# A change to a kernel

A Trainium2 kernel in raw Bass. Each change is traced through the code before it is run; then its result is given, and at the end why.

## The inputs

From the reference program:

~~~python
kernel_name = 'mk_macaron_d2_jaxref_r8_0972d0'
~~~

The reference program's inputs, by name, type and shape:

~~~text
L0_attn_u: float32 [1, 2048, 512]
L0_attn_Lambda_ri: float32 [64, 2]
L0_attn_p_ri: float32 [64, 2]
L0_attn_q_ri: float32 [64, 2]
L0_attn_Vc_ri: float32 [64, 64, 2]
L0_attn_Ct_ri: float32 [1, 64, 2]
L0_attn_Bp: float32 [64, 1]
L0_attn_D: float32 [1]
L0_attn_log_step: float32 [1]
L0_ffn_qweight: int32 [512, 384]
L0_ffn_weight_scale: float32 [512, 1]
L0_ffn_weight_zero_point: float32 [512, 1]
L0_ffn_bias: float32 [512]
L1_attn_Lambda_ri: float32 [64, 2]
L1_attn_p_ri: float32 [64, 2]
L1_attn_q_ri: float32 [64, 2]
L1_attn_Vc_ri: float32 [64, 64, 2]
L1_attn_Ct_ri: float32 [1, 64, 2]
L1_attn_Bp: float32 [64, 1]
L1_attn_D: float32 [1]
L1_attn_log_step: float32 [1]
L1_ffn_W_gate: float32 [1376, 512]
L1_ffn_W_up: float32 [1376, 512]
L1_ffn_W_down: float32 [512, 1376]
~~~

## The kernel

This version passes the check below. Parts that the changes do not touch are left out, as marked.

~~~python
from contextlib import ExitStack
from dataclasses import dataclass
import numpy as np
import concourse.bass as bass
from concourse import mybir
F32 = mybir.dt.float32
F32R = mybir.dt.float32r
I32 = mybir.dt.int32
ALU = mybir.AluOpType
ACT = mybir.ActivationFunctionType
AX = mybir.AxisListType
P = 128
ROWS = 2048
D = 512
F = 1376
NS = 64
EPS = 1e-5
TILES = ROWS // P
KT = D // P
FT = (F + P - 1) // P
CONST_COLUMNS = 5
BLK = 4
STATS_AHEAD, RSTD_AHEAD, NORM_AHEAD, XT_AHEAD, BIAS_AHEAD = 7, 6, 5, 4, 1
LN_SLOTS = 8
SECOND_AT = TILES + 2
XT_SLOTS = 4
EMB_SLOTS = 2
UNITS = 4
UTILES = 8
STEPS = UNITS * FT
PASSES = 2 * FT
WD_RING = 3
HALF_D = D // 2
S4, A22, A11, A12, S2, S1, S3 = range(7)
A21_RAW = S4
RAW_BLOCKS = 4
FIRST_OPERANDS, LAST_OPERANDS = (A11, S3 + 1), (S4, A22 + 1)
B11, B21, B22, T1, T2, T3, T4N = range(7)
M1, M2, M6, M5, M7, M4, M3 = range(1, 8)
C11, U2, T_SUM, U3, C22, C21, C12 = range(1, 8)
READS = 7
HALF = KT // 2
(LAM_R, LAM_I, P_R, P_I, Q_R, Q_I, CT_R, CT_I, LOGSTEP, D_0, D_1) = range(11)
VC0 = 12
BP0 = VC0 + 2 * NS
IDENT, CAUSAL, TWIST_C1, TWIST_S, TWIST_C2 = 0, P, 2 * P, 4 * P, 6 * P
NPLUS = 8 * P
FOLD = NPLUS + 2 * KT
TABCOLS = FOLD + HALF
PARCOLS = BP0 + NS
@dataclass(frozen=True)
class Item:
    kind: str
    layer: int
    tile: int
    number: int
    x_from: tuple
def unit_tile(u, half, r):
    return UTILES * (u % 2) + 2 * r + half
def plan_items():
    items, last, counts = [], {}, {"light": 0, "prep": 0}
    def light(kind, layer, tile):
        n = counts["light"]
        items.append(Item(kind, layer, tile, n, last.get(tile, ("load", 0))))
        last[tile] = ("light", n + 1)
        counts["light"] = n + 1
    def prep(tile):
        items.append(Item("prep", 0, tile, counts["prep"], last[tile]))
        counts["prep"] += 1
    def ffn(u):
        for half in range(2):
            for r in range(BLK):
                last[unit_tile(u, half, r)] = ("ffn", UTILES * u + BLK * half + r + 1)
    for t in range(TILES):
        light("quant", 0, t)
    for t in range(TILES):
        light("conv", 0, t)
    after = {UTILES - 1 + p: (p,) for p in range(UTILES)}
    for t in range(TILES):
        light("quant", 0, t)
        for p in after.get(t, ()):
            prep(p)
    before_units = len(items)
    starts = {0: before_units}
    for t in range(UTILES, TILES):
        prep(t)
    ffn(0)
    starts[1] = len(items)
    for t in range(UTILES):
        light("conv", 1, t)
    for t in range(UTILES):
        prep(t)
    ffn(1)
    starts[2] = len(items)
    for t in range(UTILES, TILES):
        light("conv", 1, t)
    for t in range(UTILES, TILES):
        prep(t)
    starts[3] = len(items)
    return items, before_units, starts
ITEMS, PRE, UNIT_ITEMS = plan_items()
LIGHTS_BEFORE_UNITS = 3 * TILES
EMBEDDED = {0: 0, 1: UTILES, 2: UTILES, 3: 0}
STATS_OF_STEP = {u: {f: [] for f in range(FT)} for u in range(UNITS)}
for _u in range(UNITS - 1):
    for _e in range(EMBEDDED[_u]):
        STATS_OF_STEP[_u][_e].append(UNIT_ITEMS[_u] + _e)
    for _p in range(UTILES):
        _f = 7 + _p // 2 if EMBEDDED[_u] else 1 + _p
        STATS_OF_STEP[_u][_f].append(UNIT_ITEMS[_u] + EMBEDDED[_u] + _p)
PAIR_BEFORE_PASS = {-1: 0, 1: 1, 3: 2, 5: 3}
def pair_items(pair):
    u, s = pair // BLK, pair % BLK
    if u == 0:
        return [n for n in range(PRE) if ITEMS[n].kind == "prep" and ITEMS[n].number // 2 == pair]
    n = UNIT_ITEMS[u - 1] + EMBEDDED[u - 1] + 2 * s
    return [n, n + 1]
def is_light(n):
    return ITEMS[n].kind != "prep"
def tp_bank(n):
    if n < PRE:
        return n % 4
    if is_light(n):
        return 2
    s, i = (ITEMS[n].number % UTILES) // 2, ITEMS[n].number % 2
    return (2 if s % 2 == 0 else 0) + i
def embedded_item(u, e):
    return UNIT_ITEMS[u] + e
def build(nc, x_in, params, qweight, qshift, qrows, qbias, wgu, wdown, cos_in, sin_in, omega_in, table_in, out):
    with ExitStack() as ctx:
        cursor = [(nc.sbuf_base + 255) // 256 * 256]
        def overlay(name, shape, dt, at):
            return nc.alloc_sbuf_tensor_at(name, shape, dt, offset=at)
        def nbytes(shape):
            return (int(np.prod(shape[1:])) * 4 + 31) // 32 * 32
        def sb(name, shape, dt):
            at = cursor[0]
            cursor[0] += nbytes(shape)
            return overlay(name, shape, dt, at), at
        def sem(name):
            return ctx.enter_context(nc.semaphore(name))
        X, _ = sb("x_rows", [P, TILES, D], F32)
# ... lines 143 to 154 left out
        GU, _ = sb("gate_up", [P, 3, D], F32)
        TMP1, tmp1_at = sb("pair_work", [P, 3, D], F32)
        LN, _ = sb("normalised", [P, LN_SLOTS, D], F32)
# ... lines 158 to 165 left out
        silu_warm, _ = sb("silu_of_a_constant", [P, 1], F32)
        assert cursor[0] <= nc.sbuf_usable_end, (cursor[0], nc.sbuf_usable_end)
        Wr = overlay("raw_weights", [P, 2, 2, 7, 2 * P], F32, w_at)
        WDr = overlay("raw_down", [P, WD_RING, 2, D], F32, wd_at)
        saved_w = nc.dram_tensor("saved_weights", (FT, P, 2, 7, 2 * P), F32).ap()
        saved_wd = nc.dram_tensor("saved_down", (FT, P, 2, D), F32).ap()
        m1, u2, u3 = SNAP[:, 0, :], SNAP[:, 1, :], SNAP[:, 2, :]
        g0, u1, g1 = GU[:, 0, :], GU[:, 1, :], GU[:, 2, :]
        XF = [overlay(f"pair_first_{i}", [P, 2, P], F32, at) for i, at in enumerate((snap_at, tmp1_at))]
        XG = [overlay(f"pair_second_{i}", [P, 2, P], F32, at + 1024) for i, at in enumerate((snap_at, tmp1_at))]
        TS = [overlay(f"pair_sums_{i}", [P, 4, 2, P], F32, at + 2048) for i, at in enumerate((snap_at, tmp1_at))]
        XTh = overlay("xt_hi", [P, KT, XT_SLOTS, P], F32R, r_at)
        XTl = overlay("xt_lo", [P, KT, XT_SLOTS, P], F32R, r_at + 4 * KT * XT_SLOTS * P)
        Qh = overlay("dequant_hi", [P, KT, D], F32R, h1_at)
        Ql = overlay("dequant_lo", [P, KT, D], F32R, h1_at + 4 * KT * D)
# ... lines 181 to 183 left out
        TOEh, TOEl = (TOE0h, TOE1h), (TOE0l, TOE1l)
        assert 8 * KT * D + 12 * D <= FT * D * 4
        sc = [op_at]
        def scratch(name, shape, dt=F32):
            t = overlay(name, shape, dt, sc[0])
            sc[0] += nbytes(shape)
            return t
# ... lines 191 to 222 left out
        toe = scratch("toeplitz_f32", [P, 2, D])
        assert sc[0] <= w_at + 4 * 7 * 2 * P
        ONES, HALVES = 0, 1
        front = [ctx.enter_context(nc.psum_tensor(f"front{i}", [P, D], F32)) for i in range(4)]
        acc = [ctx.enter_context(nc.psum_tensor(f"acc{i}", [P, D], F32)) for i in range(BLK)]
        def sum_of(k, product):
            return front[(7 * k + product) % 2]
# ... lines 230 to 240 left out
        x_first_in = [sem("x_in_tiles_0_1"), sem("x_in_tiles_2_3")]
        x_in_sem = {g: sem(f"x_in_{g}") for g in range(1, TILES // BLK)}
        setup_dve = sem("setup_dve")
        setup_pool = sem("setup_pool")
# ... lines 245 to 284 left out
        wd_saved = [sem(f"wd_saved_{i}") for i in range(WD_RING)]
        wd_in = [sem(f"wd_in_{i}") for i in range(WD_RING)]
        w_step = sem("weight_sums")
        w_hi = sem("weight_hi")
        w_ready = sem("weight_ready")
        wd_hi = sem("down_weight_hi")
        wd_ready = sem("down_weight_ready")
        m_ready = sem("product_ready")
        snap_done = sem("snapshot_done")
        front_read = sem("front_read")
        silu_done = sem("silu_done")
        first_made = sem("first_hidden_made")
        h1_made = sem("second_hidden_made")
        hid_hi = sem("hidden_hi_done")
        hid_ready = sem("hidden_ready")
        pass_done = sem("down_pass_done")
        down_ready = sem("down_ready")
        pair_copied = sem("pair_copied")
        pair_hi = sem("pair_hi")
        pair_step = sem("pair_sums_made")
        pair_lo = sem("pair_lo")
        sums_hi = sem("pair_sums_hi")
        sums_lo = sem("pair_sums_lo")
        block = ctx.enter_context(nc.Block())
        x_v = x_in.rearrange("o (t p) d -> p (o t) d", p=P)
        out_v = out.rearrange("o (t p) d -> p (o t) d", p=P)
        LOADS_OF_X = {**{t: x_first_in[t // 2] for t in range(BLK)}, **{t: x_in_sem[t // BLK] for t in range(BLK, TILES)}}
        QUANTS_BEFORE = {0: 0, 2: TILES}
        def x_tile(t):
            return X[:, t:t + 1, :].rearrange("p o d -> p (o d)")
        def wait_rows(eng, n):
            source, count = ITEMS[n].x_from
            if source == "load":
                eng.wait_ge(LOADS_OF_X[ITEMS[n].tile], 16)
            elif source == "light":
                eng.wait_ge(light_updated, count)
            else:
                eng.wait_ge(ffn_updated, count)
        def wait_pass(eng, q):
            if q % FT == FT - 1:
                eng.wait_ge(down_ready, (q // FT + 1) * BLK)
            else:
                eng.wait_ge(pass_done, q // FT * (FT - 1) + q % FT + 1)
        def xt_buffers(n):
            l = ITEMS[n].number
            if n < PRE:
                return XTh[:, :, l % XT_SLOTS, :], XTl[:, :, l % XT_SLOTS, :], XT_SLOTS
            return XEh[:, :, l % EMB_SLOTS, :], XEl[:, :, l % EMB_SLOTS, :], EMB_SLOTS
        def sum_bank(n):
            l = ITEMS[n].number
            if n >= PRE:
                return front[3]
            return acc[l % 2] if l < TILES else acc[(l + 1) % (BLK - 1)]
        def quant_number(n):
            l = ITEMS[n].number
            return l if l < TILES else l - TILES
        def stats_step(dve, n):
            wait_rows(dve, n)
            if n >= LN_SLOTS:
                dve.wait_ge(norm_done, n - LN_SLOTS + 1)
            nc.vector.bn_stats(bnst[:, n % LN_SLOTS, :], x_tile(ITEMS[n].tile)).then_inc(stats_raw, 1)
        def aggregate_step(dve, n):
            dve.wait_ge(stats_raw, n + 1)
            nc.vector.bn_aggr(mv[:, n % LN_SLOTS, :], bnst[:, n % LN_SLOTS, :]).then_inc(stats_ready, 1)
        def rstd_step(pool, n):
            slot = n % LN_SLOTS
            pool.wait_ge(stats_ready, n + 1)
            nc.gpsimd.tensor_tensor(minus_mean[:, slot, :], mv[:, slot, 0:1], consts[:, 2:3], ALU.mult
                                    ).then_inc(mean_negated, 1)
            nc.gpsimd.tensor_tensor(veps[:, slot, :], mv[:, slot, 1:2], consts[:, 0:1], ALU.add).then_inc(eps_added, 1)
            pool.wait_ge(eps_added, n + 1)
            nc.gpsimd.tensor_tensor(rstd[:, slot, :], veps[:, slot, :], consts[:, 1:2], ALU.pow).then_inc(rstd_made, 1)
            pool.wait_ge(rstd_made, n + 1)
            pool.wait_ge(mean_negated, n + 1)
            nc.gpsimd.tensor_tensor(nmr[:, slot, :], minus_mean[:, slot, :], rstd[:, slot, :], ALU.mult
                                    ).then_inc(rstd_ready, 1)
        def norm_step(act, n):
            slot = n % LN_SLOTS
            if n >= LN_SLOTS:
                act.wait_ge(transposed, n - LN_SLOTS + 1)
            act.wait_ge(rstd_ready, n + 1)
            nc.scalar.activation(LN[:, slot, :], x_tile(ITEMS[n].tile), ACT.Identity, bias=nmr[:, slot, :],
                                 scale=rstd[:, slot, :]).then_inc(norm_done, 1)
        def transpose_step(pe, n):
            pe.wait_ge(norm_done, n + 1)
            o = front[tp_bank(n)]
            for j in range(KT):
                last = nc.tensor.transpose(o[:, j * P:(j + 1) * P], LN[:, n % LN_SLOTS, j * P:(j + 1) * P], ident[:])
            last.then_inc(transposed, 1)
        def bank(n):
            return front[tp_bank(n)][:, :].rearrange("p (j r) -> p j r", j=KT)
        def xt_hi_step(act, n):
            hi, _, slots = xt_buffers(n)
            l = ITEMS[n].number
            if l >= slots:
                act.wait_ge(acc_ready, l - slots + 1)
            act.wait_ge(transposed, n + 1)
            nc.scalar.activation(hi, bank(n), ACT.Copy).then_inc(xt_hi_done, 1)
        def xt_lo_step(dve, n):
            hi, lo, _ = xt_buffers(n)
            dve.wait_ge(xt_hi_done, ITEMS[n].number + 1)
            nc.vector.tensor_tensor(lo, bank(n), hi.bitcast(F32), ALU.subtract).then_inc(xt_ready, 1)
        def update_step(dve, n):
            dve.wait_ge(acc_ready, ITEMS[n].number + 1)
            xt = x_tile(ITEMS[n].tile)
            nc.vector.tensor_tensor(xt, sum_bank(n)[:], xt, ALU.add).then_inc(light_updated, 1)
        def operand(t, first, last, s):
            return t[:, first:last, :, s * P:(s + 1) * P]
        def pair_copies(act, pair):
# ... lines 394 to 396 left out
            if pair >= 2:
                act.wait_ge(pair_step, 4 * (pair - 1))
            if pair >= BLK and s == 0:
                act.wait_ge(front_read, READS * FT * (pair // BLK))
            nc.scalar.activation(XF[w][:], bank(a)[:, 0:2, :], ACT.Copy).then_inc(pair_copied, 1)
# ... lines 402 to 421 left out
        def pair_lows(dve, pair):
            s = pair % BLK
            a, b = pair_items(pair)
            nc.vector.tensor_tensor(operand(OPl, B11, B21 + 1, s), bank(a).rearrange("p (h j) r -> p h j r", h=2),
                                    operand(OPh, B11, B21 + 1, s).bitcast(F32), ALU.subtract).then_inc(pair_lo, 1)
            nc.vector.tensor_tensor(operand(OPl, B22, B22 + 1, s), bank(b)[:, 2:4, :].unsqueeze(1),
                                    operand(OPh, B22, B22 + 1, s).bitcast(F32), ALU.subtract).then_inc(pair_lo, 1)
        def sums_hi_step(act, pair):
            act.wait_ge(pair_step, 4 * pair + 4)
            nc.scalar.activation(operand(OPh, T1, T4N + 1, pair % BLK), TS[pair % 2][:], ACT.Copy).then_inc(sums_hi, 1)
        def sums_lo_step(pool, pair, which):
            s, w = pair % BLK, pair % 2
            pool.wait_ge(sums_hi, pair + 1)
            for i in which:
                nc.gpsimd.tensor_tensor(operand(OPl, T1 + i, T1 + i + 1, s), TS[w][:, i:i + 1, :, :],
                                        operand(OPh, T1 + i, T1 + i + 1, s).bitcast(F32), ALU.subtract
                                        ).then_inc(sums_lo, 1)
        def wait_pair_banks(eng, pair):
            eng.wait_ge(pair_lo, 2 * pair + 2)
        def second_of_pair(n):
            return n < PRE and ITEMS[n].kind == "prep" and ITEMS[n].number % 2 == 1
        HI, LO = 0, 1
        def flat(t, k, part, first, last):
            return t[:, k % 2, part, first:last, :].rearrange("p o c -> p (o c)")
        def weight_hi(act, k, first, last):
            if first == A22:
                act.wait_ge(w_in[k % 2], 16 * (k // 2 + 1))
            else:
                act.wait_ge(w_step, 4 * k + 4)
            nc.scalar.activation(flat(W, k, HI, first, last), flat(Wr, k, LO, first, last), ACT.Copy).then_inc(w_hi, 1)
        def weight_hi_raw(act, k):
            weight_hi(act, k, A22, A12 + 1)
        def weight_hi_sums(act, k):
            weight_hi(act, k, S2, S3 + 1)
            weight_hi(act, k, S4, S4 + 1)
        def raw_block(k, i):
            return flat(Wr, k, LO, i, i + 1)
        def weight_sums_a(dve, k):
            dve.wait_ge(w_in[k % 2], 16 * (k // 2 + 1))
            nc.vector.tensor_tensor(raw_block(k, S1), raw_block(k, A21_RAW), raw_block(k, A22), ALU.add).then_inc(w_step, 1)
            nc.vector.tensor_tensor(raw_block(k, S3), raw_block(k, A11), raw_block(k, A21_RAW), ALU.subtract
                                    ).then_inc(w_step, 1)
        def weight_sums_b(dve, k):
            dve.wait_ge(w_step, 4 * k + 2)
            nc.vector.tensor_tensor(raw_block(k, S2), raw_block(k, S1), raw_block(k, A11), ALU.subtract
                                    ).then_inc(w_step, 1)
            dve.wait_ge(w_step, 4 * k + 3)
            nc.vector.tensor_tensor(raw_block(k, S4), raw_block(k, A12), raw_block(k, S2), ALU.subtract
                                    ).then_inc(w_step, 1)
        def weight_lows(dve, k):
            dve.wait_ge(w_step, 4 * k + 4)
            for i, (first, last) in enumerate(((A22, A12 + 1), (S2, S3 + 1), (S4, S4 + 1))):
                dve.wait_ge(w_hi, 3 * k + i + 1)
                nc.vector.tensor_tensor(flat(W, k, LO, first, last), flat(Wr, k, LO, first, last),
                                        flat(W, k, HI, first, last).bitcast(F32), ALU.subtract).then_inc(w_ready, 1)
        def down_weight_hi(act, q):
            act.wait_ge(wd_in[q % WD_RING], 16 * (q // WD_RING + 1))
            nc.scalar.activation(WD[:, q % WD_RING, HI, :], WDr[:, q % WD_RING, LO, :], ACT.Copy).then_inc(wd_hi, 1)
        def down_weight_lo(pool, q):
            pool.wait_ge(wd_hi, q + 1)
            nc.gpsimd.tensor_tensor(WD[:, q % WD_RING, LO, :], WDr[:, q % WD_RING, LO, :],
                                    WD[:, q % WD_RING, HI, :].bitcast(F32), ALU.subtract).then_inc(wd_ready, 1)
        @block.sync
        def _(sp):
            sp.dma_start(par[:], params).then_inc(params_in, 16)
            def load_first_x(h):
                two = slice(2 * h, 2 * h + 2)
                sp.dma_start(X[:, two, :], x_v[:, two, :]).then_inc(x_first_in[h], 16)
            def load_quantised(j):
                sp.dma_start(qraw[:, j, :], qweight[:, j, :]).then_inc(quant_in[j], 16)
# ... lines 492 to 507 left out
            def load_raw(k):
                if k >= 2:
                    sp.wait_ge(m_ready, 7 * (k - 1))
                    sp.wait_ge(w_saved[k % 2], 16 * (k // 2))
                sp.dma_start(Wr[:, k % 2, LO, 0:RAW_BLOCKS, :].rearrange("p o c -> p (o c)"), wgu[:, k, :]
                             ).then_inc(w_in[k % 2], 16)
            def save_weights(k):
                sp.wait_ge(w_ready, 3 * (k + 1))
                sp.dma_start(saved_w[k].rearrange("p h o c -> p (h o c)"),
                             W[:, k % 2].rearrange("p h o c -> p (h o c)").bitcast(F32)).then_inc(w_saved[k % 2], 16)
            def load_raw_down(q):
                if q >= WD_RING:
                    wait_pass(sp, q - WD_RING)
                    sp.wait_ge(wd_saved[q % WD_RING], 16 * (q // WD_RING))
                sp.dma_start(WDr[:, q % WD_RING, LO, :], wdown[:, q, :]).then_inc(wd_in[q % WD_RING], 16)
            def save_down(q):
                sp.wait_ge(wd_ready, q + 1)
                sp.dma_start(saved_wd[q].rearrange("p h c -> p (h c)"),
                             WD[:, q % WD_RING].rearrange("p h c -> p (h c)").bitcast(F32)).then_inc(wd_saved[q % WD_RING], 16)
            def store(u, half, r0, r1):
                sp.wait_ge(ffn_updated, UTILES * u + BLK * half + r1)
                tiles = slice(unit_tile(u, half, r0), unit_tile(u, half, r1 - 1) + 1, 2)
                sp.dma_start(out_v[:, tiles, :], X[:, tiles, :]).then_inc(stored, 16)
# ... lines 531 to 555 left out
        def _(pool):
            TT = nc.gpsimd.tensor_tensor
            values = (EPS, -0.5, -1.0, float(np.e), 2.0)
            for i, value in enumerate(values):
                nc.gpsimd.memset(consts[:, i:i + 1], value).then_inc(const_ready, 1)
            nc.gpsimd.memset(rhs1[:], 0.0).then_inc(const_ready, 1)
            nc.gpsimd.memset(rhs2[:], 0.0).then_inc(const_ready, 1)
            assert len(values) == CONST_COLUMNS
            for i, value in enumerate((1.0, 0.5)):
                nc.gpsimd.memset(spread[:, i, :], value).then_inc(spread_ready, 1)
            pool.wait_ge(const_ready, CONST_COLUMNS + 2)
            minus, euler, two = consts[:, 2:3], consts[:, 3:4], consts[:, 4:5]
            chain = [0]
            def link(ins):
                chain[0] += 1
                ins.then_inc(setup_pool, 1)
                pool.wait_ge(setup_pool, chain[0])
            def col(c):
                return par[:, c:c + 1]
# ... lines 575 to 583 left out
            def dequant_lo(j):
                pool.wait_ge(dequant_hi, j + 1)
                TT(Ql[:, j, :], wq[:, j, :], Qh[:, j, :].bitcast(F32), ALU.subtract).then_inc(dequant_split, 1)
# ... lines 587 to 592 left out
            dequant_lo(2)
            for n in range(XT_SLOTS, RSTD_AHEAD):
                rstd_step(pool, n)
            def bias_step(n):
                pool.wait_ge(norm_done, n + 1)
                nc.gpsimd.tensor_tensor(x_tile(ITEMS[n].tile), x_tile(ITEMS[n].tile), biasB[:], ALU.add
                                        ).then_inc(bias_added, 1)
            NUMERATORS_AT = 1
            def numerators():
                pool.wait_ge(b_ready, 1)
                for a, (ur, ui) in enumerate(((CT_R, CT_I), (Q_R, Q_I))):
                    wide = lambda c: col(c).to_broadcast([P, 2])
                    TT(part[:, 0, :], vec[:, 0, :], wide(ur), ALU.mult)
# ... lines 606 to 609 left out
                    link(TT(num_i[:, a, :], part[:, 2, :], part[:, 3, :], ALU.subtract))
                pool.wait_ge(rstd_ready, NUMERATORS_AT + RSTD_AHEAD + 1)
                for layer in range(2):
                    rows = slice(layer * NS, layer * NS + NS)
# ... lines 614 to 621 left out
            def invert(c):
                cols = slice(c * P, (c + 1) * P)
                pool.wait_ge(den_recip, c + 1)
                TT(Rr[:, cols], den_r[:, cols], tmp[:, cols], ALU.mult).then_inc(inv_den_ready, 1)
                TT(Ri[:, cols], den_i[:, cols], tmp[:, cols], ALU.mult).then_inc(inv_den_ready, 1)
            pool.wait_ge(bias_ready, 1)
            for n in range(BIAS_AHEAD):
                bias_step(n)
            for n in range(PRE):
                if n + RSTD_AHEAD < PRE:
                    rstd_step(pool, n + RSTD_AHEAD)
                if n + BIAS_AHEAD < PRE and ITEMS[n + BIAS_AHEAD].kind == "quant":
                    bias_step(n + BIAS_AHEAD)
                if n == NUMERATORS_AT:
                    numerators()
# ... lines 637 to 641 left out
                for later, which in ((3, (0, 1)), (2, (2, 3))):
                    if n + later < PRE and second_of_pair(n + later):
                        sums_lo_step(pool, ITEMS[n + later].number // 2, which)
                if n == PRE - 3:
                    down_weight_lo(pool, 0)
            def load_split(k, operands, product, arrived):
                if k >= STEPS:
                    return
                f, o = k % FT, slice(*operands)
                pool.wait_ge(m_ready, 7 * (k - 2) + product)
                if k - 2 < FT:
                    pool.wait_ge(w_saved[k % 2], 16 * ((k - 2) // 2 + 1))
                if k < 2 * FT:
                    pool.wait_ge(w_saved[f % 2], 16 * (f // 2 + 1))
                nc.gpsimd.dma_start(W[:, k % 2, :, o, :].rearrange("p h o c -> p h (o c)"),
                                 saved_w[f][:, :, o, :].rearrange("p h o c -> p h (o c)")).then_inc(arrived[k % 2], 16)
            def load_down(q):
                if q >= UNITS * PASSES:
                    return
                f = q % FT
                wait_pass(pool, q - WD_RING)
                if q - WD_RING < FT:
                    pool.wait_ge(wd_saved[q % WD_RING], 16 * ((q - WD_RING) // WD_RING + 1))
                if q < 2 * FT:
                    pool.wait_ge(wd_saved[f % WD_RING], 16 * (f // WD_RING + 1))
                nc.gpsimd.dma_start(WD[:, q % WD_RING].rearrange("p h c -> p (h c)"),
                                    saved_wd[f].rearrange("p h c -> p (h c)")).then_inc(wd_split_in[q % WD_RING], 16)
            def second_hidden(k):
                f, u = k % FT, k // FT
                pool.wait_ge(silu_done, 2 * k + 2)
                pool.wait_ge(front_read, READS * k + C22)
                if u:
                    pool.wait_ge(hid_ready, PASSES * (u - 1) + FT + f + 1)
                TT(H1[:, f, :], g1, u1, ALU.mult).then_inc(h1_made, 1)
            for u in range(UNITS):
                for f in range(FT):
                    k, q = FT * u + f, PASSES * u + f
                    if f:
                        second_hidden(k - 1)
                    for n in STATS_OF_STEP[u].get(f - 1, ()):
                        rstd_step(pool, n)
                    if q + 1 < FT:
# ... lines 684 to 693 left out
                for j in range(-1, FT - 1):
                    load_down(PASSES * u + FT + j + WD_RING)
                    if u + 1 < UNITS and 1 <= j <= 2 * BLK:
                        sums_lo_step(pool, BLK * (u + 1) + (j - 1) // 2, (0, 1) if j % 2 else (2, 3))
        @block.scalar
        def _(act):
            def den_scale():
                act.wait_ge(coef_ready, 1)
                act.wait_ge(omega_in_sem, 16)
                nc.scalar.activation(den_r[:], om[:, 0, :], ACT.Copy, scale=small[:, 1:2]).then_inc(den_scaled, 1)
                nc.scalar.activation(den_i[:], om[:, 2, :], ACT.Copy, scale=small[:, 8:9]).then_inc(den_scaled, 1)
            def den_square():
                act.wait_ge(den_ready, 2)
                nc.scalar.activation(mag[:], den_r[:], ACT.Square).then_inc(den_squared, 1)
                nc.scalar.activation(tmp[:], den_i[:], ACT.Square).then_inc(den_squared, 1)
            def toe_round(layer):
                act.wait_ge(toe_ready, layer + 1)
                nc.scalar.activation(TOEh[layer][:], toe[:, layer, :], ACT.Copy).then_inc(toe_hi, 1)
            def dequant_round(j):
                act.wait_ge(dequant_ready, j + 1)
                nc.scalar.activation(Qh[:, j, :], wq[:, j, :], ACT.Copy).then_inc(dequant_hi, 1)
            act.wait_ge(const_ready, CONST_COLUMNS + 2)
            nc.scalar.activation(silu_warm[:], consts[:, 0:1], ACT.Silu)
            act.wait_ge(rows_spread, 3)
            nc.scalar.activation(biasB[:], acc[1][:], ACT.Copy).then_inc(bias_ready, 1)
            norm_step(act, 0)
            norm_step(act, 1)
            for j in range(KT):
                dequant_round(j)
                xt_hi_step(act, j)
                if j < 2:
                    norm_step(act, j + 2)
            norm_step(act, XT_SLOTS)
            den_scale()
            for n in range(PRE):
                m = n + XT_AHEAD
                if m < PRE and is_light(m):
                    xt_hi_step(act, m)
                elif m < PRE and second_of_pair(m):
                    pair_copies(act, ITEMS[m].number // 2)
                if n + NORM_AHEAD < PRE:
                    norm_step(act, n + NORM_AHEAD)
                if n + 3 < PRE and second_of_pair(n + 3):
                    sums_hi_step(act, ITEMS[n + 3].number // 2)
                if n == 1:
                    den_square()
                if n in (13, SECOND_AT + 6):
                    toe_round(0 if n == 13 else 1)
                if n == PRE - 6:
                    weight_hi_raw(act, 0)
                if n == PRE - 4:
                    weight_hi_sums(act, 0)
                    down_weight_hi(act, 0)
            def snapshot(k):
                act.wait_ge(m_ready, 7 * k + M1)
                nc.scalar.activation(m1, sum_of(k, M1)[:], ACT.Copy).then_inc(snap_done, 1)
            def silu(k, t, read):
                act.wait_ge(front_read, READS * k + read)
                nc.scalar.activation(t, t, ACT.Silu).then_inc(silu_done, 1)
            def hidden_hi(q, src):
                if q >= 2:
                    wait_pass(act, q - 2)
                nc.scalar.activation(Hh[:, q % 2, :], src, ACT.Copy).then_inc(hid_hi, 1)
            def second_hidden_hi(u, j):
                act.wait_ge(h1_made, FT * u + j + 1)
                hidden_hi(PASSES * u + FT + j, H1[:, j, :])
            for u in range(UNITS):
                for f in range(FT):
# ... lines 762 to 766 left out
                    if k + 1 < FT:
                        weight_hi_raw(act, k + 1)
                    for n in STATS_OF_STEP[u].get(f - 1, ()):
                        norm_step(act, n)
                    if k + 1 < FT:
                        weight_hi_sums(act, k + 1)
# ... lines 773 to 780 left out
                for j in range(FT):
                    if u + 1 < UNITS and j in (0, 2, 4, 6):
                        pair_copies(act, BLK * (u + 1) + j // 2)
                    if u + 1 < UNITS and j in (1, 3, 5, 7):
                        sums_hi_step(act, BLK * (u + 1) + j // 2)
                    if j + 1 < FT:
                        second_hidden_hi(u, j + 1)
                    if j == 1:
                        for n in STATS_OF_STEP[u][FT - 1]:
                            norm_step(act, n)
        @block.vector
        def _(dve):
            chain = [0]
            def link(ins):
                chain[0] += 1
                ins.then_inc(setup_dve, 1)
                dve.wait_ge(setup_dve, chain[0])
            V = nc.vector
            def col(c):
                return par[:, c:c + 1]
# ... lines 801 to 808 left out
            def dequantise(j):
                dve.wait_ge(quant_in[j], 16)
                link(V.tensor_scalar(qraw[:, j, :], qraw[:, j, :], qsh[:, 0:1], 63,
                                     ALU.logical_shift_right, ALU.bitwise_and))
                link(V.tensor_tensor(wq[:, j, :], qraw[:, j, :], acc[2][:], ALU.subtract))
                V.tensor_tensor(wq[:, j, :], wq[:, j, :], acc[3][:], ALU.mult).then_inc(dequant_ready, 1)
            def early_stats(n):
                stats_step(dve, n)
                aggregate_step(dve, n)
            early_stats(0)
# ... lines 819 to 834 left out
            xt_lo_step(dve, 3)
            for n in range(XT_SLOTS + 1, STATS_AHEAD):
                early_stats(n)
            def denominators_re():
                dve.wait_ge(den_scaled, 2)
                link(V.scalar_tensor_tensor(out=den_r[:], in0=om[:, 1, :], scalar=nlr, in1=den_r[:],
                                            op0=ALU.mult, op1=ALU.add))
                V.scalar_tensor_tensor(out=den_r[:], in0=om[:, 2, :], scalar=col(LAM_I), in1=den_r[:],
                                       op0=ALU.mult, op1=ALU.add).then_inc(den_ready, 1)
            def denominators_im():
                V.scalar_tensor_tensor(out=den_i[:], in0=om[:, 1, :], scalar=nli, in1=den_i[:],
                                       op0=ALU.mult, op1=ALU.add).then_inc(den_ready, 1)
            def reciprocal(c):
                cols = slice(c * P, (c + 1) * P)
                dve.wait_ge(mag_ready, 1)
                V.reciprocal(tmp[:, cols], mag[:, cols]).then_inc(den_recip, 1)
            def cauchy_sum(a, b, ri):
                return kk[:, :, :, 4 * ri + 2 * a + b]
            plus = [tab[:, NPLUS + ri * KT:NPLUS + (ri + 1) * KT].unsqueeze(2).to_broadcast([P, KT, 2]) for ri in range(2)]
            w = [cm[:, i] for i in range(16)]
            def cmul(o_r, o_i, ar, ai, br, bi):
                V.tensor_tensor(w[12], ar, br, ALU.mult)
                V.tensor_tensor(w[13], ai, bi, ALU.mult)
                V.tensor_tensor(w[14], ar, bi, ALU.mult)
                link(V.tensor_tensor(w[15], ai, br, ALU.mult))
                V.tensor_tensor(o_r, w[12], w[13], ALU.subtract)
                link(V.tensor_tensor(o_i, w[14], w[15], ALU.add))
            def resolvent():
                dve.wait_ge(cauchy_ready, 1)
                dve.wait_ge(tables_in, 16)
                link(V.tensor_copy(kk[:].rearrange("p c l e -> p (c l e)"), acc[2][:, 0:KT * 16]))
                cmul(w[0], w[1], cauchy_sum(1, 1, 0), cauchy_sum(1, 1, 1), plus[0], plus[1])
                link(V.tensor_scalar(w[0], w[0], 1.0, None, ALU.add))
                V.tensor_tensor(w[2], w[0], w[0], ALU.mult)
                link(V.tensor_tensor(w[3], w[1], w[1], ALU.mult))
                link(V.tensor_tensor(w[2], w[2], w[3], ALU.add))
                link(V.reciprocal(w[3], w[2]))
                V.tensor_tensor(w[0], w[0], w[3], ALU.mult)
                link(V.scalar_tensor_tensor(out=w[1], in0=w[1], scalar=-1.0, in1=w[3], op0=ALU.mult, op1=ALU.mult))
            def roots():
                cmul(w[4], w[5], cauchy_sum(0, 1, 0), cauchy_sum(0, 1, 1), cauchy_sum(1, 0, 0), cauchy_sum(1, 0, 1))
                cmul(w[6], w[7], w[4], w[5], plus[0], plus[1])
                cmul(w[8], w[9], w[6], w[7], w[0], w[1])
                V.tensor_tensor(w[10], cauchy_sum(0, 0, 0), w[8], ALU.subtract)
                link(V.tensor_tensor(w[11], cauchy_sum(0, 0, 1), w[9], ALU.subtract))
                V.tensor_scalar(at_r[:], w[10], 2.0 / D, None, ALU.mult)
                link(V.tensor_scalar(at_i[:], w[11], 2.0 / D, None, ALU.mult))
            even, odd = fold[:, 4], fold[:, 5]
            def fold_roots():
                apart = tab[:, FOLD:FOLD + HALF].unsqueeze(2).to_broadcast([P, HALF, 2])
                r, r_, i, i_ = at_r[:, 0:HALF], at_r[:, HALF:KT], at_i[:, 0:HALF], at_i[:, HALF:KT]
                V.tensor_tensor(fold[:, 0], r_, apart, ALU.mult)
                link(V.tensor_tensor(fold[:, 1], i, i_, ALU.subtract))
                V.tensor_tensor(even, r, fold[:, 0], ALU.add)
                V.tensor_tensor(fold[:, 2], fold[:, 1], apart, ALU.mult)
                link(V.tensor_tensor(fold[:, 3], r_, fold[:, 0], ALU.subtract))
                link(V.tensor_tensor(odd, fold[:, 2], fold[:, 3], ALU.add))
            def twist(layer, parts=range(HALF)):
                for c in parts:
                    e, o = even[:, c, layer:layer + 1], odd[:, c, layer:layer + 1]
                    c1, sn, c2 = (tab[:, at + c * P:at + (c + 1) * P] for at in (TWIST_C1, TWIST_S, TWIST_C2))
                    V.tensor_scalar(tw[:, 0, :], sn, o, None, ALU.mult)
                    link(V.tensor_scalar(tw[:, 1, :], c2, o, None, ALU.mult))
                    V.scalar_tensor_tensor(out=A1[:, layer, c, :], in0=c1, scalar=e, in1=tw[:, 0, :],
                                           op0=ALU.mult, op1=ALU.add)
                    last = V.scalar_tensor_tensor(out=A2[:, layer, c, :], in0=sn, scalar=e, in1=tw[:, 1, :],
                                                  op0=ALU.mult, op1=ALU.subtract)
                    if c < HALF - 1:
                        link(last)
                    else:
                        last.then_inc(twisted_ready, 1)
            def strip(layer):
                dve.wait_ge(toeplitz_sum, layer + 1)
                link(V.tensor_copy(toe[:, layer, :], acc[2 + layer][:]))
                link(V.tensor_tensor(toe[:, layer, 0:P], toe[:, layer, 0:P], tab[:, CAUSAL:CAUSAL + P], ALU.mult))
                V.scalar_tensor_tensor(out=toe[:, layer, 0:P], in0=tab[:, IDENT:IDENT + P], scalar=col(D_0 + layer),
                                       in1=toe[:, layer, 0:P], op0=ALU.mult, op1=ALU.add).then_inc(toe_ready, 1)
            def strip_lo(layer):
                dve.wait_ge(toe_hi, layer + 1)
                V.tensor_tensor(TOEl[layer][:], toe[:, layer, :], TOEh[layer][:].bitcast(F32),
                                ALU.subtract).then_inc(toe_split, 1)
            for n in range(PRE):
                if n + STATS_AHEAD < PRE:
                    stats_step(dve, n + STATS_AHEAD)
                if ITEMS[n].kind == "quant":
                    dve.wait_ge(bias_added, quant_number(n) + 1)
                if is_light(n):
                    update_step(dve, n)
                m = n + XT_AHEAD
                if m < PRE and is_light(m):
                    xt_lo_step(dve, m)
                elif m < PRE and second_of_pair(m):
                    pair_sums(dve, ITEMS[m].number // 2)
                    pair_lows(dve, ITEMS[m].number // 2)
                if n + STATS_AHEAD < PRE:
                    aggregate_step(dve, n + STATS_AHEAD)
                if n == 0:
                    denominators_re()
                if n == 1:
                    denominators_im()
                if n in range(3, 3 + KT):
                    reciprocal(n - 3)
                if n == 8:
                    resolvent()
                if n == 9:
                    roots()
                if n == 10:
                    fold_roots()
                    twist(0)
                if n == SECOND_AT:
                    twist(1, (0,))
                if n == SECOND_AT + 2:
                    twist(1, (1,))
                if n in (14, SECOND_AT + 7):
                    strip_lo(0 if n == 14 else 1)
                if n in (13, SECOND_AT + 6):
                    strip(0 if n == 13 else 1)
                if n == PRE - 6:
                    weight_sums_a(dve, 0)
                if n == PRE - 5:
                    weight_sums_b(dve, 0)
                if n == PRE - 3:
                    weight_lows(dve, 0)
            def add(k, product, read, out, other):
                dve.wait_ge(m_ready, 7 * k + product)
                assert read in (C11, U2, T_SUM, U3, C22, C21, C12)
                V.tensor_tensor(out, sum_of(k, product)[:], other, ALU.add).then_inc(front_read, 1)
            def first_gate(k):
                dve.wait_ge(snap_done, k + 1)
                if k:
                    dve.wait_ge(hid_ready, (k - 1) // FT * PASSES + (k - 1) % FT + 1)
                add(k, M2, C11, g0, m1)
            def middle_sums_a(k):
                add(k, M6, U2, u2, m1)
            def middle_sums_b(k):
                dve.wait_ge(front_read, READS * k + U2)
                if k:
                    dve.wait_ge(h1_made, k)
                add(k, M5, T_SUM, g1, u2)
            def middle_sums_c(k):
                add(k, M7, U3, u3, u2)
                dve.wait_ge(front_read, READS * k + T_SUM)
                add(k, M7, C22, u1, g1)
            def first_hidden(k):
                dve.wait_ge(front_read, READS * k + U3)
                add(k, M4, C21, u3, u3)
                dve.wait_ge(front_read, READS * k + C21)
                dve.wait_ge(silu_done, 2 * k + 1)
                V.tensor_tensor(g0, u3, g0, ALU.mult).then_inc(first_made, 1)
            def second_gate(k):
                add(k, M3, C12, g1, g1)
            def hidden_lo(q, src):
                dve.wait_ge(hid_hi, q + 1)
                V.tensor_tensor(Hl[:, q % 2, :], src, Hh[:, q % 2, :].bitcast(F32), ALU.subtract).then_inc(hid_ready, 1)
            def ffn_update(u, half, r):
                dve.wait_ge(down_ready, UTILES * u + BLK * half + r + 1)
                xt = x_tile(unit_tile(u, half, r))
                V.scalar_tensor_tensor(out=xt, in0=acc[r][:], scalar=0.5, in1=xt, op0=ALU.mult, op1=ALU.add
                                       ).then_inc(ffn_updated, 1)
            for u in range(UNITS):
                for f in range(FT):
# ... lines 996 to 1004 left out
                    if k + 1 < FT:
                        weight_lows(dve, k + 1)
                    if f == 0 and u:
                        for r in range(BLK):
                            ffn_update(u - 1, 1, r)
                    if 2 <= f < 2 + EMBEDDED[u]:
                        update_step(dve, embedded_item(u, f - 2))
                    for n in STATS_OF_STEP[u][f]:
                        stats_step(dve, n)
                        aggregate_step(dve, n)
                    if 1 <= f <= EMBEDDED[u]:
# ... lines 1016 to 1023 left out
                for j in range(FT):
                    if u + 1 < UNITS and j in (0, 2, 4, 6):
                        pair_sums(dve, BLK * (u + 1) + j // 2)
                    if u + 1 < UNITS and j in (1, 3, 5, 7):
                        pair_lows(dve, BLK * (u + 1) + j // 2)
                    if j + 1 < FT:
# ... lines 1030 to 1033 left out
        def _(pe):
            T = nc.tensor
# ... lines 1036 to 1040 left out
            pe.wait_ge(ident_in, 16)
            for n in range(XT_AHEAD):
                transpose_step(pe, n)
            def products(n):
# ... lines 1045 to 1047 left out
                for j in range(KT):
                    if it.kind == "quant":
                        wh, wl, lo = Qh[:, j, :], Ql[:, j, :], 0
                        if it.number == 0 and j < KT - 1:
                            pe.wait_ge(dequant_split, j + 1)
                        if it.number == 0 and j == KT - 1:
                            pe.wait_ge(dequant_split_last, 1)
                        if it.number == 1 and j == 0:
                            pe.wait_ge(bias_ready, 1)
                    else:
                        wh, wl, lo = TOEh[it.layer][:, 0:D - j * P], TOEl[it.layer][:, 0:D - j * P], j * P
                    o = o_all[:, lo:D]
# ... lines 1060 to 1063 left out
            def cauchy():
                pe.wait_ge(inv_den_ready, 2 * KT)
                pe.wait_ge(numer_ready, 8)
                for c in range(KT):
                    o = acc[2][:, c * 16:(c + 1) * 16]
                    T.matmul(o, Rr[:, c * P:(c + 1) * P], rhs1[:].rearrange("p l e -> p (l e)"), start=True, stop=False)
                    last = T.matmul(o, Ri[:, c * P:(c + 1) * P], rhs2[:].rearrange("p l e -> p (l e)"),
                                    start=False, stop=True)
                last.then_inc(cauchy_ready, 1)
            def toeplitz(layer):
                pe.wait_ge(twisted_ready, layer + 1)
                pe.wait_ge(waves_in, 32)
                for c in range(HALF):
                    T.matmul(acc[2 + layer][:], A1[:, layer, c, :], cosT[:, c, :], start=(c == 0), stop=False)
                    last = T.matmul(acc[2 + layer][:], A2[:, layer, c, :], sinT[:, c, :], start=False,
                                    stop=(c == HALF - 1))
                last.then_inc(toeplitz_sum, 1)
            for n in range(PRE):
                l = ITEMS[n].number
                if is_light(n):
                    pe.wait_ge(xt_ready, l + 1)
                    if ITEMS[n].kind == "conv":
                        pe.wait_ge(toe_split, ITEMS[n].layer + 1)
                    if 2 <= l < TILES:
                        pe.wait_ge(light_updated, l - 1)
                    if l >= TILES:
                        pe.wait_ge(light_updated, l - 2)
                    products(n)
# ... lines 1092 to 1101 left out
            def down(q, rs):
# ... lines 1103 to 1109 left out
                for r in rs:
                    if f == 0 and half:
                        pe.wait_ge(ffn_updated, UTILES * u + r + 1)
                    elif f == 0 and u:
                        pe.wait_ge(ffn_updated, UTILES * (u - 1) + BLK + r + 1)
                    elif f == 0:
                        pe.wait_ge(light_updated, LIGHTS_BEFORE_UNITS)
# ... lines 1117 to 1125 left out
            def embedded_products(n):
                l = ITEMS[n].number
                pe.wait_ge(xt_ready, l + 1)
                pe.wait_ge(toe_split, ITEMS[n].layer + 1)
                if n in UNIT_ITEMS.values():
                    wait_pair_banks(pe, ITEMS[n - 1].number // 2 - 1)
                pe.wait_ge(light_updated, l)
                products(n)
            def embedded_transposes(n):
                if n in UNIT_ITEMS.values():
                    wait_pair_banks(pe, ITEMS[n - 1].number // 2 - 1)
                else:
                    pe.wait_ge(xt_ready, ITEMS[n].number)
                transpose_step(pe, n)
            def pair_transposes(pair):
# ... lines 1141 to 1153 left out
            ALL = list(range(BLK))
            def product(k, which, a, b):
                o = sum_of(k, which)[:]
                for j in range(2):
                    wh, wl = (W[:, k % 2, part, a, j * P:(j + 1) * P] for part in (HI, LO))
                    xh, xl = OPh[:, b, j, :], OPl[:, b, j, :]
                    T.matmul(o, wh, xh, start=(j == 0), stop=False)
                    T.matmul(o, wh, xl, start=False, stop=False)
                    last = T.matmul(o, wl, xh, start=False, stop=(j == 1))
                last.then_inc(m_ready, 1)
# ... lines 1164 to 1211 left out
def constants():
# ... lines 1213 to 1233 left out
    return {
        "cos_in": f(rows(cos)), "sin_in": f(rows(sin)), "omega_in": f(np.stack([1 - wr, 1 + wr, wi])),
        "table_in": f(table), "qshift": np.tile(np.array([0, 6, 0, 0], np.int32), P // 4).reshape(P, 1),
# ... lines 1237 to 1251 left out
    def blocks(w):
        return np.pad(w.T, ((0, 0), (0, pad))).reshape(KT, P, FT, P).transpose(1, 2, 0, 3)
# ... lines 1254 to 1263 left out
_INS = ["x_in", "params", "qweight", "qshift", "qrows", "qbias", "wgu", "wdown", "cos_in", "sin_in", "omega_in",
        "table_in"]
def kernel(**inputs):
    import concourse.bacc as _bacc
    from concourse.bass_utils import run_bass_kernel_spmd as _run
    nc = _bacc.Bacc("TRN2", target_bir_lowering=False, num_devices=1)
    arrays = layout(inputs)
    args = [nc.dram_tensor(n, arrays[n].shape, mybir.dt.from_np(arrays[n].dtype), kind="ExternalInput").ap()
            for n in _INS]
    args.append(nc.dram_tensor("out", (1, ROWS, D), F32, kind="ExternalOutput").ap())
    build(nc, *args)
    r = _run(nc, [arrays], core_ids=[0])
    return r.results[0]["out"]
~~~

## The check

Each version is built for the chip and then run in the instruction-level simulator with its race detector on. The run must end, and the outputs must be finite and agree with the reference within bounds. A version can fail by a data race, a semaphore race, a deadlock, NaN or inf, wrong values, a read of memory that it has not written, or a refusal by the build. The simulator fills memory that was never written with NaN and refuses most reads of bytes that still belong to an earlier tile. The race detector takes semaphore waits and drains, with what follows from them, as order. Queue order serves between TensorE's matmuls and transposes, except in the row-tile case below; on another engine it does not order a compute instruction's write after an earlier compute instruction's read, whatever the distance. It also counts as data races, when nothing orders them, two engines on one PSUM bank and 32-partition quadrant, reads included; two matmuls from different row tiles of one tiling mode into one bank and quadrant; and two Pool instructions in which different Q7 cores both read or both write the same 16 partitions, the cores being counted from each operand's start partition. A wait on an engine's compute instruction covers its earlier compute instructions. Most reads of SBUF or PSUM bytes last written under another tensor's name are refused, padding included.

## Change 1, to the kernel above

~~~diff
--- before.py
+++ after.py
@@ -20,7 +20,7 @@
 FT = (F + P - 1) // P
 CONST_COLUMNS = 5
 BLK = 4
-STATS_AHEAD, RSTD_AHEAD, NORM_AHEAD, XT_AHEAD, BIAS_AHEAD = 7, 6, 5, 4, 1
+STATS_AHEAD, RSTD_AHEAD, NORM_AHEAD, XT_AHEAD, BIAS_AHEAD = 8, 7, 6, 4, 1
 LN_SLOTS = 8
 SECOND_AT = TILES + 2
 XT_SLOTS = 4
@@ -73,13 +73,19 @@
                 last[unit_tile(u, half, r)] = ("ffn", UTILES * u + BLK * half + r + 1)
     for t in range(TILES):
         light("quant", 0, t)
-    for t in range(TILES):
+    for t in range(UTILES):
         light("conv", 0, t)
-    after = {UTILES - 1 + p: (p,) for p in range(UTILES)}
-    for t in range(TILES):
+    for t in range(UTILES // 2):
         light("quant", 0, t)
-        for p in after.get(t, ()):
-            prep(p)
+        light("conv", 0, UTILES + t)
+    for step in ("q4 c12 p0 q5 p1 c13", "q6 c14 p2 q7 p3 c15", "q8 q9 p4 q10 p5 q11", "q12 p6 q13 p7 q14 q15"):
+        for word in step.split():
+            if word[0] == "p":
+                prep(int(word[1:]))
+            else:
+                light({"q": "quant", "c": "conv"}[word[0]], 0, int(word[1:]))
+    assert all(i.x_from[0] == "load" or n - next(m for m, o in enumerate(items) if o.kind != "prep"
+               and o.number == i.x_from[1] - 1) >= STATS_AHEAD for n, i in enumerate(items))
     before_units = len(items)
     starts = {0: before_units}
     for t in range(UTILES, TILES):
@@ -309,7 +315,6 @@
         x_v = x_in.rearrange("o (t p) d -> p (o t) d", p=P)
         out_v = out.rearrange("o (t p) d -> p (o t) d", p=P)
         LOADS_OF_X = {**{t: x_first_in[t // 2] for t in range(BLK)}, **{t: x_in_sem[t // BLK] for t in range(BLK, TILES)}}
-        QUANTS_BEFORE = {0: 0, 2: TILES}
         def x_tile(t):
             return X[:, t:t + 1, :].rearrange("p o d -> p (o d)")
         def wait_rows(eng, n):
@@ -336,8 +341,7 @@
                 return front[3]
             return acc[l % 2] if l < TILES else acc[(l + 1) % (BLK - 1)]
         def quant_number(n):
-            l = ITEMS[n].number
-            return l if l < TILES else l - TILES
+            return sum(1 for m in range(n) if ITEMS[m].kind == "quant")
         def stats_step(dve, n):
             wait_rows(dve, n)
             if n >= LN_SLOTS:
@@ -725,6 +729,8 @@
                     norm_step(act, j + 2)
             norm_step(act, XT_SLOTS)
             den_scale()
+            for n in range(XT_SLOTS + 1, NORM_AHEAD):
+                norm_step(act, n)
             for n in range(PRE):
                 m = n + XT_AHEAD
                 if m < PRE and is_light(m):
@@ -914,12 +920,12 @@
                 V.tensor_tensor(TOEl[layer][:], toe[:, layer, :], TOEh[layer][:].bitcast(F32),
                                 ALU.subtract).then_inc(toe_split, 1)
             for n in range(PRE):
-                if n + STATS_AHEAD < PRE:
-                    stats_step(dve, n + STATS_AHEAD)
                 if ITEMS[n].kind == "quant":
                     dve.wait_ge(bias_added, quant_number(n) + 1)
                 if is_light(n):
                     update_step(dve, n)
+                if n + STATS_AHEAD < PRE:
+                    stats_step(dve, n + STATS_AHEAD)
                 m = n + XT_AHEAD
                 if m < PRE and is_light(m):
                     xt_lo_step(dve, m)
~~~

### Trace

1. The hunks in order.
   - Constants: STATS/RSTD/NORM_AHEAD become 8/7/6. This moves use of the 8 slots of `bnst`, `mv`, `rstd`, `nmr` and `LN`.
   - `plan_items`: layer-0 convs, second quants and preps are interleaved; an assert is added.
   - `QUANTS_BEFORE` is deleted.
   - `quant_number` becomes a count of earlier quants, used for `bias_added`.
   - ACT: an extra `norm_step` loop follows `den_scale()`.
   - DVE: `stats_step(n + STATS_AHEAD)` moves after `update_step(n)`.

2. The plan by hand.
   - q0-q15 at n=0..15; c0-c7 at 16..23; then q0 24, c8 25, q1 26, c9 27, q2 28, c10 29, q3 30, c11 31.
   - q4 32, c12 33, p0 34, q5 35, p1 36, c13 37, q6 38, c14 39, p2 40, q7 41, p3 42, c15 43.
   - q8 44, q9 45, p4 46, q10 47, p5 48, q11 49, q12 50, p6 51, q13 52, p7 53, q14 54, q15 55.
   - PRE is 56 with 48 lights, so `LIGHTS_BEFORE_UNITS` = 48 holds. Every tile still runs quant, conv, quant, prep.

3. Does the assert hold? The smallest distance is q0 at 24 against c0 at 16, which is 8. Others: q1 26-17=9, q3 30-19=11, q8 44-25=19, q13 52-37=15, q15 55-43=12, p0 34-24=10, p6 51-38=13, p7 53-41=12. All are at least 8, so the module imports.

4. Could DVE wait on its own later update? `stats_step(24)` is issued in iteration 16 and waits `light_updated` >= 17. `update_step(16)` now stands just before it and supplies 17. In general, a producer index of at most n is always issued first. At the old position, distance 8 would have hung; the move cures that.

5. Are 8 slots enough for a lead of 8?
   - Stats n+8 writes `bnst` slot n%8 after `norm_done` >= n+1. Norm n follows `rstd_ready`, hence the Pool reads of `mv`, `minus_mean` and `veps`, hence the aggregate of n. One wait therefore covers the old uses of that slot.
   - ACT issues norm n in iteration n-6, so the wait can be met. Pool's writes for n+7 wait for `stats_ready` n+8, whose stats waited for norm n-1: closed transitively.
   - `LN` for norm n+6 needs `transposed` >= n-1, i.e. item n-2, which lies well behind PE's four-item lead.

6. Prologue counts. DVE early stats run to 7, reading tile 7 behind `x_in_sem[1]`. Pool makes rstd 4, 5, 6. ACT makes norms 0..3, then 4, then the new loop makes exactly 5; iteration 0 then makes 6. Without the loop norm 5 would be skipped, so the count is exact. Norm 5 waits `rstd_ready` 6, produced before Pool's `bias_ready` wait. The last trip makes norm 55 at n=49, stats 55 at n=47 and rstd 55 at n=48.

7. Is there a cycle among the engines?
   - Pool iteration n needs stats n+7 from DVE iteration n-1, now behind update n-1. That update needs the bias of n-1, issued in Pool iteration n-2: no cycle.
   - Norm n+6 needs rstd from Pool iteration n-1.
   - `numerators()` waits for `rstd_ready` 1+7+1=9; rstd 8 is issued just before it, fed by DVE iteration 0, whose update needs bias 0 and products of item 0. `den_square()` in ACT iteration 1 needs DVE iteration 1, which needs bias 1 from Pool iteration 0. It drains. Part of `numerators` is left out.

8. `bias_added`. Pool issues `bias_step` once per quant in item order. For n=24 the count of earlier quants is 16, wait 17; for n=32 it is 20, wait 21; for n=55 it is 31, wait 32. The former formula would have given l-16 with l=25 for q1 at n=26, i.e. 9, one off per conv; the new one is exact. The bias writes X after `norm_done` of that item, which follows the stats read, and the update waits for it.

9. Light-numbered resources. `xt_buffers` and `sum_bank` go by `number`, which stays consecutive in issue order. `xt_hi_step` for m=n+4 waits for `acc_ready` of light l-4, whose index is at most n. `acc[(l+1) % 3]` is reused at l-3, and PE waits `light_updated` >= l-2, which is that count. No printed wait on these assumed the old kinds.

10. Pair banks. Preps sit at (34,36), (40,42), (46,48), (51,53): banks 2/0, 0/2, 2/0, 3/1. The first bank is needed again by item a+4, transposed around iteration a, while the pair is consumed by ACT and DVE in iteration b-4 = a-2. The spacing of 2 equals the old spacing. The PE wait for banks is partly left out, as are `pair_copies`, `pair_sums` and `pair_transposes`. Sums: ACT issues `sums_hi` at b-3, Pool the lows at b-3 and b-2, all after `pair_sums` at b-4. For pair 3 that is 49, 50 and 51, inside the loop.

11. Do earlier pair writes clobber setup scratch at `op_at`? Pair 0 is now handled at iteration 32, formerly 38. The last printed DVE scratch use is `strip_lo(1)` at 25. Its copy waits for transpose 36, which follows norm 36 and stats 36, issued by DVE in iteration 28. A wait on that DVE instruction covers 25, and `toe_hi` had already covered ACT's read of `toe`. Ordered.

12. Does a conv now read TOE0 after it is overwritten? Layer-0 convs run until 43, past the first pair writes at 32. The TOE placement lines are left out. The printed assert gives 8·4·512 + 12·512 = 22528 = 11·512·4 bytes, so the H1 area holds Qh, Ql and three 2048-byte rows. TOE1 is read by embedded convs while H1 is live, so it cannot be in H1; TOE0h and TOE0l fit there. H1 is first written by `second_hidden(0)` inside unit 0, behind product and `front_read` waits, after PE's item 55. Nothing printed clashes.

13. The deleted `QUANTS_BEFORE` has no printed reader, and the changed `quant_number` did not use it. No operand, buffer or PSUM allocation is new, so legality and space stay as they were.

14. Weighing: the riskiest new access is stats 24 on tile 0 straight after update 16, closed by `eng.wait_ge(light_updated, count)` with update 16 issued first. Next are the shared slots at lead 8, closed by `dve.wait_ge(norm_done, n - LN_SLOTS + 1)`. The residue is the unseen TOE0 placement and PE bank waits. The forecast is a pass.

Verdict before the run: it passes the check (chance of passing: 86 in 100).

### Result

The version passed the check. It also gave the right result on a Trainium2 chip.

## Why change 1 passed

A near version produced NaN or inf:

~~~text
NonfiniteError: front1 has 65536 nan elements, 100%
~~~

From that version to this one:

~~~diff
--- before.py
+++ after.py
@@ -730,4 +730,6 @@
             norm_step(act, XT_SLOTS)
             den_scale()
+            for n in range(XT_SLOTS + 1, NORM_AHEAD):
+                norm_step(act, n)
             for n in range(PRE):
                 m = n + XT_AHEAD
~~~

The easiest thing to break was the chain of norms once `NORM_AHEAD` rises from 5 to 6. ACT makes norms 0 to 3, then `norm_step(act, XT_SLOTS)` makes norm 4, and iteration 0 of the main loop makes norm `n + NORM_AHEAD` = 6. Only the added `for n in range(XT_SLOTS + 1, NORM_AHEAD)` makes norm 5.

The near version lacks those two lines. The semaphore does not expose the gap: norm 6 lifts `norm_done` to 6, exactly what `transpose_step(5)` waits for with `pe.wait_ge(norm_done, n + 1)`. PE then reads `LN` slot 5, which nothing has written and the simulator has filled with NaN. `tp_bank(5)` is 5 % 4 = 1, and 128 × 512 = 65536, which matches "front1 has 65536 nan elements, 100%". The deciding rule comes from the code and the check: a wait on a count does not prove which item raised it, and unwritten memory is NaN.

The larger leads also hold because `stats_step` now follows `update_step`. Stats 24, at iteration 16, waits `light_updated` >= 17, which update 16 has just been issued to supply. Slot reuse at lead 8 waits for `norm_done` >= n+1. The near version on a chip: not run.

The trace in hindsight. The forecast was right, and step 6 decided it: "Without the loop norm 5 would be skipped", which the near version's message bears out. Steps 4, 5 and 7 give sound reasons for the order, slots and progress.

Step 8 is false in "l-16 with l=25 for q1 at n=26, i.e. 9, one off per conv". No prep precedes n=26, so l=26 and the old formula gives 10. The new count is 17, so the old one is 7 too low there and 8 too low at q0. Its verdict on the new formula stands.

Steps 10 and 12 rested partly on left-out lines (PE bank waits, pair helpers, the TOE0 placement, which was a guess). The pass settles these doubts for the check, and the chip run gave the right result.

To carry over. When a software-pipeline lead constant grows, count the prologue's items against the first item of the main loop, for every engine. A counting semaphore can reach its value through the next item and let a reader into a slot that was skipped.
